# Splitting the FFN's reload of its stacked operand `stk` into two halves, each with its own landing semaphore, and issuing the loads earlier

A Trainium2 kernel in raw Bass, reviewed for correctness before it was run.

## The reference

~~~python
import numpy as np
import jax
import jax.numpy as jnp
def _softmax(x, axis=-1):
    return jax.nn.softmax(x, axis=axis)
def _gelu(x):
    return jax.nn.gelu(x, approximate=True)
def _silu(x):
    return jax.nn.silu(x)
def _sigmoid(x):
    return jax.nn.sigmoid(x)
def _layernorm(x, axis=-1, eps=1e-05):
    m = jnp.mean(x, axis=axis, keepdims=True)
    v = jnp.var(x, axis=axis, keepdims=True)
    return (x - m) / jnp.sqrt(v + eps)
def _scatter_add(tgt, idx, src, axis=0):
    return tgt.at[idx].add(src)
def _segment_sum(src, seg, n):
    return jax.ops.segment_sum(src, seg, n)
kernel_name = 'mk_hybrid_d1_jaxref_r8_db9910'
def setup_inputs(seed: int=0):
    np.random.seed(seed)
    _w = jnp.asarray
    def _L0_attn_a_setup():
        import jax, jax.numpy as jnp
        import numpy as np
        D_MODEL = 256
        NUM_HEADS = 16
        DK = D_MODEL // NUM_HEADS
        key = jax.random.key(seed)
        kx, kq, kk, kv, ko = jax.random.split(key, 5)
        s = 1.0 / np.sqrt(D_MODEL)
        return {'x': jax.random.normal(kx, (4, 256, D_MODEL), dtype=jnp.float32), 'Wq': jax.random.normal(kq, (D_MODEL, D_MODEL), dtype=jnp.float32) * s, 'Wk': jax.random.normal(kk, (D_MODEL, D_MODEL), dtype=jnp.float32) * s, 'Wv': jax.random.normal(kv, (D_MODEL, D_MODEL), dtype=jnp.float32) * s, 'Wo': jax.random.normal(ko, (D_MODEL, D_MODEL), dtype=jnp.float32) * s}
    _L0_attn_a_in = _L0_attn_a_setup()
    def _L0_attn_b_setup():
        import jax, jax.numpy as jnp
        import numpy as np
        B, L, H, NH = (2, 256, 256, 16)
        K = H // NH
        EPS = 1e-05
        SCALE = K ** (-0.5)
        def _gla(q, k, v, g):
            def step(S, xs):
                q_t, k_t, v_t, g_t = xs
                S = jnp.exp(g_t)[:, :, None] * S + k_t[:, :, None] * v_t[:, None, :]
                o_t = jnp.einsum('bk,bkv->bv', q_t, S)
                return (S, o_t)
            S0 = jnp.zeros((q.shape[0], q.shape[2], v.shape[2]), dtype=q.dtype)
            xs = (jnp.swapaxes(q, 0, 1), jnp.swapaxes(k, 0, 1), jnp.swapaxes(v, 0, 1), jnp.swapaxes(g, 0, 1))
            _, o = jax.lax.scan(step, S0, xs)
            return jnp.swapaxes(o, 0, 1)
        key = jax.random.key(seed)
        k0, k1, k2, k3, k4 = jax.random.split(key, 5)
        std = 0.02
        return {'hidden_states': jax.random.normal(k0, (B, L, H), dtype=jnp.float32), 'Wq': jax.random.normal(k1, (K, H), dtype=jnp.float32) * std, 'Wk': jax.random.normal(k2, (K, H), dtype=jnp.float32) * std, 'Wog': jax.random.normal(k3, (H, H), dtype=jnp.float32) * std, 'Wig': jax.random.normal(k4, (H, H), dtype=jnp.float32) * std, 'g_weight': jnp.ones((H,), dtype=jnp.float32)}
    _L0_attn_b_in = _L0_attn_b_setup()
    def _L0_ffn_setup():
        import jax, jax.numpy as jnp
        import numpy as np
        HIDDEN = 256
        INTER = 1024
        COMPRESSION = 128.9
        def _n_ctrl(out_size, in_size):
            return max(16, int(out_size * in_size / COMPRESSION))
        def _catmull_rom_grid(n_ctrl, n_samples):
            t = np.linspace(0.0, n_ctrl - 1.0, n_samples, dtype=np.float64)
            i = np.clip(np.floor(t).astype(np.int64), 0, n_ctrl - 2)
            f = (t - i).astype(np.float32)
            idx = np.stack([np.clip(i + k, 0, n_ctrl - 1) for k in (-1, 0, 1, 2)], axis=0)
            return (jnp.asarray(idx.astype(np.int32)), jnp.asarray(f))
        def spline_reconstruct(control_points, out_size, in_size):
            n = out_size * in_size
            idx, f = _catmull_rom_grid(control_points.shape[0], n)
            p0, p1, p2, p3 = (control_points[idx[0]], control_points[idx[1]], control_points[idx[2]], control_points[idx[3]])
            f2 = f * f
            f3 = f2 * f
            w = 0.5 * (2.0 * p1 + (p2 - p0) * f + (2.0 * p0 - 5.0 * p1 + 4.0 * p2 - p3) * f2 + (3.0 * p1 - p0 - 3.0 * p2 + p3) * f3)
            return w.reshape(out_size, in_size)
        key = jax.random.key(seed)
        k0, k1, k2, k3 = jax.random.split(key, 4)
        hidden_states = jax.random.normal(k0, (4, 256, HIDDEN), dtype=jnp.float32)
        gate_cp = jax.random.normal(k1, (_n_ctrl(INTER, HIDDEN),), dtype=jnp.float32) * 0.02
        up_cp = jax.random.normal(k2, (_n_ctrl(INTER, HIDDEN),), dtype=jnp.float32) * 0.02
        down_cp = jax.random.normal(k3, (_n_ctrl(HIDDEN, INTER),), dtype=jnp.float32) * 0.02
        return {'hidden_states': hidden_states, 'gate_cp': gate_cp, 'up_cp': up_cp, 'down_cp': down_cp}
    _L0_ffn_in = _L0_ffn_setup()
    _d = {'L0_attn_a_x': _L0_attn_a_in['x'], 'L0_attn_a_Wq': _L0_attn_a_in['Wq'], 'L0_attn_a_Wk': _L0_attn_a_in['Wk'], 'L0_attn_a_Wv': _L0_attn_a_in['Wv'], 'L0_attn_a_Wo': _L0_attn_a_in['Wo'], 'L0_attn_b_Wq': _L0_attn_b_in['Wq'], 'L0_attn_b_Wk': _L0_attn_b_in['Wk'], 'L0_attn_b_Wog': _L0_attn_b_in['Wog'], 'L0_attn_b_Wig': _L0_attn_b_in['Wig'], 'L0_attn_b_g_weight': _L0_attn_b_in['g_weight'], 'L0_ffn_gate_cp': _L0_ffn_in['gate_cp'], 'L0_ffn_up_cp': _L0_ffn_in['up_cp'], 'L0_ffn_down_cp': _L0_ffn_in['down_cp']}
    _x0 = _d['L0_attn_a_x']
    _d['L0_attn_a_x'] = jax.random.normal(jax.random.fold_in(jax.random.key(seed), 1), (16, 256, 256), dtype=_x0.dtype)
    del _x0
    return _d
def reference(L0_attn_a_x, L0_attn_a_Wq, L0_attn_a_Wk, L0_attn_a_Wv, L0_attn_a_Wo, L0_attn_b_Wq, L0_attn_b_Wk, L0_attn_b_Wog, L0_attn_b_Wig, L0_attn_b_g_weight, L0_ffn_gate_cp, L0_ffn_up_cp, L0_ffn_down_cp):
    def _L0_attn_a_ref(x, Wq, Wk, Wv, Wo):
        import jax, jax.numpy as jnp
        import numpy as np
        D_MODEL = 256
        NUM_HEADS = 16
        DK = D_MODEL // NUM_HEADS
        B, S, D = x.shape
        H, dk = (NUM_HEADS, DK)
        q = (x @ Wq.T).reshape(B, S, H, dk).transpose(0, 2, 1, 3)
        k = (x @ Wk.T).reshape(B, S, H, dk).transpose(0, 2, 1, 3)
        v = (x @ Wv.T).reshape(B, S, H, dk).transpose(0, 2, 1, 3)
        scores = jnp.einsum('bhqd,bhkd->bhqk', q, k) / jnp.sqrt(jnp.float32(dk))
        causal = jnp.tril(jnp.ones((S, S), dtype=bool))
        scores = jnp.where(causal, scores, jnp.finfo(scores.dtype).min)
        probs = jax.nn.softmax(scores, axis=-1)
        attn = jnp.einsum('bhqk,bhkd->bhqd', probs, v)
        attn = attn.transpose(0, 2, 1, 3).reshape(B, S, D)
        return attn @ Wo.T
    def _L0_attn_b_ref(hidden_states, Wq, Wk, Wog, Wig, g_weight):
        import jax, jax.numpy as jnp
        import numpy as np
        B, L, H, NH = (2, 256, 256, 16)
        K = H // NH
        EPS = 1e-05
        SCALE = K ** (-0.5)
        def _gla(q, k, v, g):
            def step(S, xs):
                q_t, k_t, v_t, g_t = xs
                S = jnp.exp(g_t)[:, :, None] * S + k_t[:, :, None] * v_t[:, None, :]
                o_t = jnp.einsum('bk,bkv->bv', q_t, S)
                return (S, o_t)
            S0 = jnp.zeros((q.shape[0], q.shape[2], v.shape[2]), dtype=q.dtype)
            xs = (jnp.swapaxes(q, 0, 1), jnp.swapaxes(k, 0, 1), jnp.swapaxes(v, 0, 1), jnp.swapaxes(g, 0, 1))
            _, o = jax.lax.scan(step, S0, xs)
            return jnp.swapaxes(o, 0, 1)
        x = hidden_states
        q = x @ Wq.T
        k_sig = jax.nn.sigmoid(x @ Wk.T)
        q = jax.nn.silu(q) * SCALE
        gf = jax.nn.log_sigmoid(-k_sig)
        o = _gla(q, k_sig, x, gf)
        go = o @ Wog.T + x @ Wig.T
        rms = o * jax.lax.rsqrt(jnp.mean(o * o, axis=-1, keepdims=True) + EPS) * g_weight
        return rms * go * jax.nn.sigmoid(go)
    def _L0_ffn_ref(hidden_states, gate_cp, up_cp, down_cp):
        import jax, jax.numpy as jnp
        import numpy as np
        HIDDEN = 256
        INTER = 1024
        COMPRESSION = 128.9
        def _n_ctrl(out_size, in_size):
            return max(16, int(out_size * in_size / COMPRESSION))
        def _catmull_rom_grid(n_ctrl, n_samples):
            t = np.linspace(0.0, n_ctrl - 1.0, n_samples, dtype=np.float64)
            i = np.clip(np.floor(t).astype(np.int64), 0, n_ctrl - 2)
            f = (t - i).astype(np.float32)
            idx = np.stack([np.clip(i + k, 0, n_ctrl - 1) for k in (-1, 0, 1, 2)], axis=0)
            return (jnp.asarray(idx.astype(np.int32)), jnp.asarray(f))
        def spline_reconstruct(control_points, out_size, in_size):
            n = out_size * in_size
            idx, f = _catmull_rom_grid(control_points.shape[0], n)
            p0, p1, p2, p3 = (control_points[idx[0]], control_points[idx[1]], control_points[idx[2]], control_points[idx[3]])
            f2 = f * f
            f3 = f2 * f
            w = 0.5 * (2.0 * p1 + (p2 - p0) * f + (2.0 * p0 - 5.0 * p1 + 4.0 * p2 - p3) * f2 + (3.0 * p1 - p0 - 3.0 * p2 + p3) * f3)
            return w.reshape(out_size, in_size)
        gate_w = spline_reconstruct(gate_cp, INTER, HIDDEN)
        up_w = spline_reconstruct(up_cp, INTER, HIDDEN)
        down_w = spline_reconstruct(down_cp, HIDDEN, INTER)
        gate = jnp.einsum('bsh,ih->bsi', hidden_states, gate_w)
        up = jnp.einsum('bsh,ih->bsi', hidden_states, up_w)
        inter = jax.nn.silu(gate) * up
        return jnp.einsum('bsi,hi->bsh', inter, down_w)
    x = L0_attn_a_x
    x = x + _L0_attn_a_ref(_layernorm(x, axis=-1), L0_attn_a_Wq, L0_attn_a_Wk, L0_attn_a_Wv, L0_attn_a_Wo)
    x = x + _L0_ffn_ref(_layernorm(x, axis=-1), L0_ffn_gate_cp, L0_ffn_up_cp, L0_ffn_down_cp)
    x = x + _L0_attn_b_ref(_layernorm(x, axis=-1), L0_attn_b_Wq, L0_attn_b_Wk, L0_attn_b_Wog, L0_attn_b_Wig, L0_attn_b_g_weight)
    x = x + _L0_ffn_ref(_layernorm(x, axis=-1), L0_ffn_gate_cp, L0_ffn_up_cp, L0_ffn_down_cp)
    return x
_drawn_inputs = setup_inputs
def setup_inputs(seed=0):
    import zlib
    import numpy as np
    out = dict(_drawn_inputs(seed))
    spreads = {'L0_attn_b_g_weight': (1.0, 0.2)}
    factors = {'L0_attn_b_Wog': 2.934}
    for name, (base, spread) in spreads.items():
        noise = np.random.default_rng([zlib.crc32(name.encode()), seed]).standard_normal(out[name].shape)
        drawn = base * np.exp(spread * noise) if base else spread * noise
        out[name] = jnp.asarray(drawn.astype(out[name].dtype))
    for name, factor in factors.items():
        out[name] = (out[name] * factor).astype(out[name].dtype)
    return out
~~~

## The kernel before

This version passed the check below.

Parts that the change does not touch are left out, as marked.

~~~python
from contextlib import ExitStack
import numpy as np
import concourse.bass as bass
from concourse import mybir
ACT = mybir.ActivationFunctionType
ALU = mybir.AluOpType
AX = mybir.AxisListType
F32 = mybir.dt.float32
F32R = mybir.dt.float32r
BF16 = mybir.dt.bfloat16
P = 128
B = 16
S = 256
D = 256
NT = B * S // P
TB = S // P
CT = D // P
H = 16
DK = D // H
HH = 8
NP = H // 2
EPS = 1e-5
NEG = -3.0e38
INTER = 1024
MT = INTER // P
N_CTRL = 2033
WIN = 6
FRONT = 2
BACK = 3
N_CP = FRONT + N_CTRL + BACK
NF = 42
NFX = 3 * NF
NB = 14
FSTEP = P + 1
FROWS = 3 * FSTEP
KG = 16
GROUPS = (0, 16, 32, 64, 96)
CROSS = 48
NEAR = (64, 96)
GR = 112
AM = 3 * P
GROW = 2.0 ** 60
BIG = 3.0e38
LEAD = 2
LAG = 4
BEHIND = 3
WDN = D + 4
HALF = 64
K_S = 3 * DK
K_ST = K_S + 2
PR = HH // 2
# ... lines 52 to 55 left out
def spline_features():
# ... lines 57 to 65 left out
    ]
    rows = np.arange(n) // D
    base = 127 * (rows // 64) + 2 * (rows % 64) - FRONT
    phi = np.zeros((n, WIN))
    for k in range(4):
# ... lines 71 to 113 left out
def build(nc, x, a_wq, a_wk, a_wv, a_wo, b_wq, b_wk, b_wog, b_wig, g_weight, cpw_in, psi_in, feat_in, mom_in,
          starts, out):
    outer = ExitStack()
    with outer:
        def sb(name, shape, dt, where=outer):
            return where.enter_context(nc.sbuf_tensor(name, shape, dt))
        sems = {}
        def sem(name):
            sems[name] = outer.enter_context(nc.semaphore(name))
            return sems[name]
        bank = [outer.enter_context(nc.psum_tensor(f"bank{n}", [P, 512], F32)) for n in range(4)]
        pair_a = outer.enter_context(nc.psum_tensor("pair_a", [P, 2, 512], F32))
        pair_b = outer.enter_context(nc.psum_tensor("pair_b", [P, 2, 512], F32))
# ... lines 127 to 129 left out
        X = sb("X", [P, NT, D], F32)
# ... lines 131 to 144 left out
        quarter = sb("quarter", [P, 1], F32)
        cst = sb("cst", [NFX, 2, MT, P], F32R)
        wd_hi = sb("wd_hi", [P, MT, D], F32R)
        wd_lo = sb("wd_lo", [P, MT, D], F32R)
# ... lines 149 to 167 left out
        with ExitStack() as at:
# ... lines 169 to 180 left out
            V = sb("V", [P, 2, TB, H, 32], F32, at)
# ... lines 182 to 190 left out
        with ExitStack() as ft:
            stk = sb("stk", [P, 2, MT, 2 * S], F32R, ft)
            xr = sb("xr", [P, 2 * TB, D], F32, ft)
            fs = sb("fs", [P, 2, 3, 2 * S], F32R, ft)
# ... lines 195 to 220 left out
        wdx = nc.dram_tensor("wdx", [INTER + 1, D], F32, kind="Internal").ap()
        fx = nc.dram_tensor("fx", [2, 3 * FROWS + P, 2 * S], F32, kind="Internal").ap()
# ... lines 223 to 233 left out
        s_ident = sem("ident_made")
        s_const = sem("constants_made")
        s_ones, s_stack = sem("first_stack_rows_set"), sem("stack_rows_set")
        s_prep_ps, s_prep_hi, s_prep_lo = sem("prep_turned"), sem("prep_high"), sem("prep_low")
        s_gc, s_gload = sem("gla_constants_made"), sem("gla_constants_loaded")
        per = {}
        def counted(name, n):
            s = sem(name)
            per[s.name] = n
            return s
        a_bn, a_mv, a_ve = counted("a_bn", 2), counted("a_mv", 2), counted("a_ve", 1)
        a_xn = counted("a_xn", 2)
        a_xl = counted("a_xl", 1)
        a_qkl = counted("a_qkl", 2)
        a_mx = counted("a_mx", NP)
        a_m = counted("a_m", 4)
        a_mh, a_ml = counted("a_mh", 2), counted("a_ml", 2)
        a_rd, a_at = counted("a_rd", 2), counted("a_at", 2)
        a_atl = counted("a_atl", 1)
        a_res = counted("a_res", 1)
        by_dve = [a_bn, a_mv, a_ve, a_xn, a_xl, a_qkl, a_mx, a_m, a_mh, a_ml, a_rd, a_at, a_atl, a_res]
        a_rs, a_pm = counted("a_rs", 1), counted("a_pm", NP)
        by_pool = [a_rs, a_pm]
        a_xh, a_qkh = counted("a_xh", 1), counted("a_qkh", 2)
        a_v, a_e = counted("a_v", 1), counted("a_e", NP)
        a_o, a_ath = counted("a_o", 2), counted("a_ath", 1)
        by_act = [a_xh, a_qkh, a_v, a_e, a_o, a_ath]
        a_xT, a_qkp, a_vp = counted("a_xT", 1), counted("a_qkp", 2), counted("a_vp", 1)
        a_sp, a_mT, a_stp = counted("a_sp", NP), counted("a_mT", 2), counted("a_stp", NP)
        a_pv, a_ot, a_atT, a_y = counted("a_pv", NP), counted("a_ot", 2), counted("a_atT", 1), counted("a_y", 1)
        by_pe = [a_xT, a_qkp, a_vp, a_sp, a_mT, a_stp, a_pv, a_ot, a_atT, a_y]
        N_STACK = 6
        a_stk = [counted(f"a_stk{h}", 16 * N_STACK) for h in range(2)]
        a_md = [counted(f"a_md{h}", 64) for h in range(2)]
        passed_dve, passed_pool = sem("passed_dve"), sem("passed_pool")
        passed_act, passed_sp = sem("passed_act"), sem("passed_sp")
        s_out = sem("out_stored")
        def ffn_semaphores():
            f = Signals()
            def own(n, count):
                return counted(f"f_{n}", count)
            f.bn, f.mv, f.nm, f.ve = own("bn", 4), own("mv", 4), own("nm", 1), own("ve", 1)
            f.xl, f.ml = own("xl", CT), own("ml", 1)
            f.up, f.il, f.res = own("up", MT), own("il", MT), own("res", 2)
            f.dve = [f.bn, f.mv, f.nm, f.ve, f.xl, f.ml, f.up, f.il, f.res]
            f.rs, f.mr = own("rs", 1), own("mr", 1)
            f.pool = [f.rs, f.mr]
            f.xn, f.xh, f.mh = own("xn", 4), own("xh", CT), own("mh", 1)
            f.si, f.ih = own("si", MT), own("ih", MT)
            f.act = [f.xn, f.xh, f.mh, f.si, f.ih]
            f.xT, f.mp = own("xT", CT), own("mp", 1)
            f.gp, f.upp, f.dp = own("gp", MT), own("upp", MT), own("dp", MT + 1)
            f.pe = [f.xT, f.mp, f.gp, f.upp, f.dp]
            f.xw, f.mw, f.ld = own("xw", 64), own("mw", 32), own("ld", 16 * MT)
            f.sp = [f.xw, f.mw, f.ld]
            return f
        f_ = ffn_semaphores()
        def gla_semaphores():
            f = Signals()
            def own(n, count=1):
                return counted(f"g_{n}", count)
            f.bn, f.mv, f.nm, f.ve, f.xl = own("bn", 2), own("mv", 2), own("nm"), own("ve"), own("xl")
            f.sf, f.rc, f.sb, f.qd, f.kd = own("sf"), own("rc", 2), own("sb"), own("qd"), own("kd")
            f.am, f.vs = own("am"), own("vs")
            f.dve = [f.bn, f.mv, f.nm, f.ve, f.xl, f.sf, f.rc, f.sb, f.qd, f.kd, f.am, f.vs]
            f.rs, f.mr = own("rs"), own("mr")
            f.rr, f.mu, f.res = own("rr"), own("mu", 2), own("res")
            f.pool = [f.rs, f.mr, f.rr, f.mu, f.res]
            f.xn, f.xh, f.gh, f.qs, f.kt, f.ks = own("xn", 2), own("xh"), own("gh"), own("qs"), own("kt"), own("ks")
            f.dt, f.de = own("dt"), own("de")
            f.wh, f.sq, f.rm, f.gs = own("wh"), own("sq", 2), own("rm", 2), own("gs")
            f.act = [f.xn, f.xh, f.gh, f.qs, f.kt, f.ks, f.dt, f.de, f.wh, f.sq, f.rm, f.gs]
            f.xT, f.qk, f.xw, f.ap, f.gi, f.o = own("xT"), own("qk"), own("xw"), own("ap"), own("gi"), own("o", 2)
            f.pe = [f.xT, f.qk, f.xw, f.ap, f.gi, f.o]
            return f
        g_ = gla_semaphores()
        def lead(eng, owned):
            for s in owned:
                eng.sem_inc(s, LEAD * per[s.name])
        def upto(s, b, k):
            return per[s.name] * (b + LEAD) + k
        def mm3(pe, dst, l_hi, l_lo, r_hi, r_lo, first, last):
            pe.matmul(dst, l_hi, r_hi, start=first, stop=False)
            pe.matmul(dst, l_hi, r_lo, start=False, stop=False)
            return pe.matmul(dst, l_lo, r_hi, start=False, stop=last)
        x_t = x.rearrange("b (t p) c -> p (b t) c", p=P)
        out_t = out.rearrange("b (t p) c -> p (b t) c", p=P)
        bank_y4 = bank_y[:, :].rearrange("p (t h w) -> p t h w", t=TB, h=HH)
        def run_periods(eng, period):
            period(0, 0, 0, prev=False)
            for b in range(1, B - 3):
                period(b, b // 2, b % 2)
            period(B - 3, B // 2 - 2, 1, nxt3=False)
            period(B - 2, B // 2 - 1, 0, nxt2=False, nxt3=False)
            period(B - 1, B // 2 - 1, 1, nxt=False, nxt2=False, nxt3=False)
        PAIRS = B // 2
        READY = (4, 7, 10)
        def group(n, after):
            return READY.index(n - after) if n - after in READY else None
        def run_pairs(period):
            def run(eng):
                period(0, 0, prev=False)
                with eng.Fori(0, PAIRS // 2 - 2) as j:
                    period(2 * j + 1, 1)
                    period(2 * j + 2, 0)
                period(PAIRS - 3, 1, nxt3=False)
                period(PAIRS - 2, 0, nxt2=False, nxt3=False)
                period(PAIRS - 1, 1, nxt=False, nxt2=False, nxt3=False)
# ... lines 342 to 357 left out
        def stack_rows(eng, u, h, r):
            for a in range(2):
                src = slice(HALF * a, HALF * a + HALF)
                rows = slice(HALF * a + DK * r, HALF * a + DK * r + DK)
                slots = slice(2 * r, 2 * r + 2) if r < 2 else slice(0, 4, 3)
                to, of = stack[rows, u, h].bitcast(F32), stage[src, h, slots, :].bitcast(F32)
                if r < 2:
                    to, of = to.rearrange("p i k s -> p i (k s)"), of.rearrange("p k s -> p (k s)")
# ... lines 366 to 374 left out
        def _(sp):
# ... lines 376 to 403 left out
                        for n in range(2):
                            max_row(sp, 0, 0, 0, n)
                    sp.wait_ge(a_qkh, upto(a_qkh, b, h + 1))
                    sp.wait_ge(a_qkl, upto(a_qkl, b, h + 1))
                    for r in range(2):
                        stack_rows(sp, b, h, r)
            sp.dma_start(cpw[:, :, :, :].rearrange("p w m k -> p (w m k)"), cpw_in).then_inc(s_cp, 16)
            sp.dma_start(flat[:, 14 * D:14 * D + MT * NF * WIN], psi_in).then_inc(s_cp, 16)
            sp.dma_start(mom[:, :, :], mom_in).then_inc(s_mom, 16)
            def store_down():
                sp.wait_ge(s_wdn, 5)
                sp.dma_start(wdx[0:INTER].rearrange("(n p) d -> p n d", p=P),
                             wdn[:, :, :, 0:D].rearrange("p q h d -> p (q h) d")).then_inc(s_wdx, 16)
                sp.dma_start(wdx[INTER:INTER + 1], wdn[0:1, 0, 0, 0:D]).then_inc(s_wdx, 16)
            def load_down(groups):
                sp.wait_ge(s_wdx, 32)
                for k in groups:
                    sp.dma_start(wd_lo[8 * k:8 * k + 8, :, :].bitcast(F32),
                                 wdx[64 * k + 1:64 * k + 65].rearrange("(m j) d -> j m d", j=8)).then_inc(s_wd, 16)
            def period(b, j, u, prev=True, nxt=True, nxt2=True, nxt3=True):
                if b < B - 4:
                    ahead = bass.ds(TB * (b + 4), TB)
                    sp.dma_start(X[:, ahead, :], x_t[:, ahead, :]).then_inc(s_x[3], 16)
                max_rows(b, u, 1)
                if nxt2:
                    stack_half(b + 2, u, 0)
                if nxt and not nxt2:
                    load_down(range(KG // 2))
                if nxt:
                    max_rows(b + 1, 1 - u, 0)
                if nxt2:
                    stack_half(b + 2, u, 1)
                if b in (1, 2):
                    sp.wait_ge(s_zero, 1)
                    sp.dma_start(copies[b - 1, :, D, :].rearrange("v (p k) -> v p k", k=32),
                                 zeros[48 * (b - 1):48 * b, :]).then_inc(s_zeros, 16)
                if b == 3:
                    sp.wait_ge(s_c, 24)
                    sp.dma_start(feat.rearrange("p r c -> p (r c)"), feat_in).then_inc(s_feat, 16)
                if b == 8:
                    store_down()
                if nxt and not nxt2:
                    f1_write_x(0, 0)
                    f1_write_moments(0, 0)
                    load_down(range(KG // 2, KG))
            copies = fx[:, 0:3 * FROWS, :].rearrange("u (v q) t -> u v q t", q=FROWS)
            def ffn(base, store, first):
                def write(u, slot, at, n, landed):
                    sp.dma_start(copies[u, 0:2, at:at + n, :].rearrange("v p t -> p v t"),
                                 fs[0:n, :, slot, :].bitcast(F32)).then_inc(landed, 16)
                    sp.dma_start(copies[u, 2, at:at + n, :], fs[0:n, 0, slot, :].bitcast(F32)).then_inc(landed, 16)
                def write_x(g, u):
                    sp.wait_ge(f_.xl, upto(f_.xl, base + g, CT))
                    sp.wait_ge(f_.ld, upto(f_.ld, base + g - 2, 16 * MT))
                    for c in range(CT):
                        write(u, c, P * c, P, f_.xw)
                def write_moments(g, u):
                    sp.wait_ge(f_.ml, upto(f_.ml, base + g, 1))
                    write(u, CT, 2 + 2 * FSTEP, P - 2, f_.mw)
                def read(g, u):
                    sp.wait_ge(f_.xw, upto(f_.xw, base + g, 64))
                    sp.wait_ge(f_.mw, upto(f_.mw, base + g, 32))
                    sp.wait_ge(f_.upp, upto(f_.upp, base + g - 1, 1))
                    for m in range(MT):
                        at = 2 + KG * m
                        rows = fx[u, at:at + 9 * FSTEP, :].rearrange("(r q) t -> r q t", q=FSTEP)[:, 0:NB, :]
                        sp.dma_start(stk[0:NFX, u, m, :].bitcast(F32), rows).then_inc(f_.ld, 16)
                def period(g, u, prev=True, nxt=True, nxt2=True, nxt3=True):
                    if nxt2 and prev:
                        write_x(g + 2, u)
                    if nxt:
                        read(g + 1, 1 - u)
                    if prev:
                        store(g - 1)
                    else:
                        first()
                    if nxt2:
                        write_moments(g + 2, u)
                return write_x, write_moments, read, run_pairs(period)
            def store(g):
                sp.wait_ge(f_.res, upto(f_.res, g + PAIRS, 2))
                sp.dma_start(out_t[:, bass.ds(2 * TB * g, 2 * TB), :],
                             X[:, bass.ds(2 * TB * g, 2 * TB), :]).then_inc(s_out, 16)
            def load_gla_constants():
                sp.wait_ge(a_res, upto(a_res, B - 1, 1))
                sp.dma_start(gw_row[:, :], g_weight.rearrange("(o c) -> o c", o=1).to_broadcast([P, D])
                             ).then_inc(s_gload, 16)
                sp.dma_start(win[:, :, :], starts).then_inc(s_gload, 16)
            f1_write_x, f1_write_moments, f1_read, run_f1 = ffn(0, lambda g: None, load_gla_constants)
            f2_write_x, f2_write_moments, f2_read, run_f2 = ffn(PAIRS, store, lambda: None)
            run_periods(sp, period)
            f1_write_x(1, 1)
            sp.wait_ge(s_zeros, 32)
            sp.wait_ge(a_stp, upto(a_stp, B - 2, NP))
            f1_read(0, 0)
            f1_write_moments(1, 1)
            f1_write_x(2, 0)
            sp.wait_ge(a_stp, upto(a_stp, B - 1, NP))
            run_f1(sp)
            f2_write_x(0, 0)
            f2_write_moments(0, 0)
            f2_read(0, 0)
            f2_write_x(1, 1)
            f2_write_moments(1, 1)
            f2_write_x(2, 0)
            run_f2(sp)
            for h in range(2):
                sp.wait_ge(f_.res, upto(f_.res, 2 * PAIRS - 1, h + 1))
                tok = slice(TB * (B - 2 + h), TB * (B - 1 + h))
                sp.dma_start(out_t[:, tok, :], X[:, tok, :]).then_inc(s_out, 16)
            sp.wait_ge(s_out, 16 * (PAIRS + 1))
        @block.gpsimd
        def _(pool):
            pool.memset(ident[:, :], 0.0).then_inc(s_ident, 1)
            pool.wait_ge(s_ident, 1)
            pool.affine_select(out=ident[:, :], in_=ident[:, :], compare_op=ALU.not_equal, fill=1.0, base=0,
                               pattern=[[-1, P]], channel_multiplier=1).then_inc(s_ident, 1)
            pool.wait_ge(s_ident, 2)
            pool.tensor_copy(ident16[:, :], ident[:, :]).then_inc(s_ident, 1)
            pool.memset(half_neg[:, :], -0.5).then_inc(s_const, 1)
            lead(pool, by_pool + f_.pool + g_.pool)
            def ones_rows(u, a):
                rows = slice(HALF * a + 2 * DK, HALF * a + HALF)
                pool.memset(stack[rows, u, :, :, 1].bitcast(F32), 1.0).then_inc(s_stack, 1)
                pool.wait_ge(s_stack, 2 * u + a)
            def rstd(b, u):
                pool.wait_ge(a_ve, upto(a_ve, b, 1))
                pool.tensor_tensor(rs[:, u, :], ve[:, u, :], half_neg[:, 0:TB], ALU.pow).then_inc(a_rs, 1)
            def mask(b, p):
                pool.wait_ge(a_e, upto(a_e, b, p + 1))
                pool.sem_inc(passed_pool, 1)
                diag = prob[:, p % 4, :, 0:2 * P].rearrange("p h (t q) -> p h t q", t=2)
                pool.affine_select(out=diag, in_=diag, compare_op=ALU.is_ge, fill=0.0, base=0,
                                   pattern=[[0, 2], [0, 2], [1, P]], channel_multiplier=-1).then_inc(a_pm, 1)
            def factor_piece(n):
                w, k = divmod(n, 8)
                if n == 0:
                    pool.wait_ge(s_cp, 32)
                    pool.wait_ge(s_prep_ps, 7)
                else:
                    pool.wait_ge(s_c, n)
                if k < 4:
                    m = slice(2 * k, 2 * k + 2)
                    pool.tensor_tensor(prod[:, m], psi[:, m], cpw[:, w, m].rearrange("p m (o k) -> p m o k", o=1)
                                       .to_broadcast([P, 2, NF, WIN]), ALU.mult).then_inc(s_c, 1)
                elif k < 6:
                    m = slice(4 * (k - 4), 4 * (k - 4) + 4)
                    pool.tensor_tensor(prod[:, m, :, 0:3], prod[:, m, :, 0:3], prod[:, m, :, 3:6],
                                       ALU.add).then_inc(s_c, 1)
                elif k == 6:
                    pool.tensor_tensor(prod[:, :, :, 0], prod[:, :, :, 0], prod[:, :, :, 1], ALU.add).then_inc(s_c, 1)
                else:
                    dst = cx[:, w, :, 0].bitcast(F32) if w < 2 else cd[:, :, :]
                    pool.tensor_tensor(dst, prod[:, :, :, 0], prod[:, :, :, 2], ALU.add).then_inc(s_c, 1)
            def low_factors(w):
                pool.wait_ge(s_ch, w + 1)
                pool.tensor_tensor(cx[:, w, :, 2], cx[:, w, :, 0].bitcast(F32), cx[:, w, :, 1].bitcast(F32),
                                   ALU.subtract).then_inc(s_c, 1)
# ... lines 562 to 662 left out
        def _(pe):
# ... lines 664 to 706 left out
            def scores(b, u, p, both=False):
# ... lines 708 to 712 left out
                for t, at_col in ((1, 0), (0, S)):
                    for n in range(2):
                        rows = slice(HALF * n, HALF * n + K_S)
                        pe.matmul(dst[:, n, at_col:at_col + S], stack[rows, u, h, p % PR, 0, P * t:P * t + P],
                                  stack[rows, u, h, p % PR, 1, :], start=(t == 1), stop=False,
                                  tile_position=(HALF * n, 0))
                return dst
            def hide_future(dst):
                for half in range(2):
                    for n in range(2):
                        rows = slice(HALF * n, HALF * n + HALF)
                        blocks = dst[:, n, P:3 * P].rearrange("p (b k) -> p b k", b=2)
                        keys = ident16[rows, rows].rearrange("p (o k) -> p o k", o=1).to_broadcast([HALF, 2, HALF])
                        i = pe.matmul(blocks[:, :, HALF * half:HALF * half + HALF], causal_neg[rows, n, half, :],
                                      keys, start=False, stop=half == 1, tile_position=(HALF * n, 0))
                i.then_inc(a_sp, 1)
            def turn_max(b, h):
# ... lines 730 to 733 left out
            def shifted(b, u, p):
# ... lines 735 to 738 left out
                for t, at_col in ((1, 0), (0, S)):
                    for n in range(2):
                        rows = slice(HALF * n, HALF * n + K_ST)
                        i = pe.matmul(pair_a[:, n, at_col:at_col + S], stack[rows, u, h, p % PR, 1, P * t:P * t + P],
                                      stack[rows, u, h, p % PR, 0, :], start=True, stop=True,
                                      tile_position=(HALF * n, 0))
                i.then_inc(a_stp, 1)
# ... lines 746 to 782 left out
            def turn_factors(n):
                w, half = divmod(n, 2)
                pe.wait_ge(s_c, 25 + w)
                for k in range(4):
                    i = pe.transpose(factor_bank[n % 2][0:NFX, P * k:P * k + P],
                                     cx[:, w, 4 * half + k].rearrange("p c f -> p (c f)").bitcast(F32), ident[:, :])
                i.then_inc(s_ct, 1)
            def turn_down(half):
                for k in range(4):
                    i = pe.transpose(factor_bank[half][0:NF, P * k:P * k + P], cd[:, 4 * half + k, :], ident[:, :])
                i.then_inc(s_ct, 1)
            def down_rows(n):
                half, c = divmod(n, 2)
                if n == 0:
                    pe.wait_ge(s_feat, 16)
                    pe.wait_ge(s_ce, 6)
                for k in range(4):
                    i = pe.matmul(factor_bank[n % 2][:, P * k:P * k + P], feat[:, 4 * half + k, P * c:P * c + P],
                                  cdT[:, 4 * half + k, :], start=True, stop=True)
                i.then_inc(s_ct, 1)
            pe.wait_ge(s_ident, 3)
# ... lines 804 to 910 left out
                            turn_max(b + 1, 0)
                    if p == 6:
                        if nxt:
                            pe.wait_ge(a_v, upto(a_v, b + 1, 1))
                        else:
                            pe.wait_ge(a_at, upto(a_at, b - 1, 2))
                        turn_o(b, 0)
                    if p == 7 and prev:
                        if nxt2:
                            pe.wait_ge(a_qkl, upto(a_qkl, b + 2, 2))
                        elif nxt:
                            pe.wait_ge(f_.ml, upto(f_.ml, 0, 1))
                        pe.wait_ge(a_res, upto(a_res, b - 2, 1))
                        proj_out(b - 1)
                    if not nxt:
                        if p == 0:
                            pe.wait_ge(a_mx, upto(a_mx, B - 1, NP))
                        if p in (1, 5):
                            if p == 5:
                                pe.wait_ge(f_.ml, upto(f_.ml, 1, 1))
                            for c in range(CT):
                                f1_turn(1 + p // 4, c, pair_b[:, c, :])
                        if p == 3:
                            f1_moments(1, pair_b[:, 0, :])
            run_attention = period
            def ffn(base, ahead, tail, first):
                def turn_in(g, c, dst):
                    pe.wait_ge(f_.xn, upto(f_.xn, base + g, 4))
                    for t in range(2 * TB):
                        i = pe.transpose(dst[:, P * t:P * t + P], xr[:, t, P * c:P * c + P],
                                         ident[:, :])
                    i.then_inc(f_.xT, 1)
                def moments(g, dst):
                    pe.wait_ge(s_moml, 1)
                    pe.wait_ge(f_.xl, upto(f_.xl, base + g, CT))
                    for c in range(CT):
                        i = mm3(pe, dst[:, :], mom_hi[:, c, :], mom_lo[:, c, :], fs[:, 0, c, :], fs[:, 1, c, :],
                                c == 0, c == CT - 1)
                    i.then_inc(f_.mp, 1)
                def down(g, m):
                    pe.wait_ge(f_.il, upto(f_.il, base + g, m + 1))
                    for t in range(2 * TB):
                        if m == 0 and t % TB == 0:
                            pe.wait_ge(f_.res, upto(f_.res, base + g - 1, 1 + t // TB))
                        tok = slice(P * t, P * t + P)
                        dst = (bank_o, bank_y)[t // TB][:, D * (t % TB):D * (t % TB) + D]
                        i = mm3(pe, dst, in_hi[:, m % LAG, tok], in_lo[:, m % LAG, tok], wd_hi[:, m, :], wd_lo[:, m, :],
                                m == 0 and t % TB == 0, m == MT - 1 and t % TB == TB - 1)
                        if m == MT - 1 and t == TB - 1:
                            i.then_inc(f_.dp, 1)
                    i.then_inc(f_.dp, 1)
                def period(g, u, prev=True, nxt=True, nxt2=True, nxt3=True):
                    for m in range(MT):
                        if m == 0:
                            pe.wait_ge(f_.ld, upto(f_.ld, base + g, 16 * MT))
                        pe.wait_ge(f_.si, upto(f_.si, base + g, m - 1))
                        pe.matmul(pair_a[:, m % 2, :], cst[:, 0, m, :], stk[0:NFX, u, m, :], start=True,
                                  stop=True).then_inc(f_.gp, 1)
                        pe.wait_ge(f_.up, upto(f_.up, base + g, m - 1))
                        pe.matmul(pair_b[:, m % 2, :], cst[:, 1, m, :], stk[0:NFX, u, m, :], start=True,
                                  stop=True).then_inc(f_.upp, 1)
                        if not prev:
                            first(m)
                        if m == BEHIND and nxt2:
                            moments(g + 2, bank_t)
                        if m == MT - 1 and nxt3:
                            pe.wait_ge(f_.ml, upto(f_.ml, base + g + 2, 1))
                            turn_in(g + 3, 0, bank_t)
                            turn_in(g + 3, 1, bank_p)
                        if m >= BEHIND or prev:
                            down(g if m >= BEHIND else g - 1, (m - BEHIND) % MT)
                        if nxt and not nxt2:
                            ahead(m)
                        if not nxt:
                            tail(m)
                def run():
                    run_pairs(period)(pe)
                    for m in range(MT - BEHIND, MT):
                        down(PAIRS - 1, m)
                return turn_in, moments, run
            def g_turn(n, u, dst=bank_t):
                pe.wait_ge(g_.xn, upto(g_.xn, n, 2))
                pe.wait_ge(g_.xl, upto(g_.xl, n - 1, 1))
                for c in range(CT):
                    for t in range(TB):
                        i = pe.transpose(dst[:, S * c + P * t:S * c + P * t + P], gx[u][:, t, P * c:P * c + P],
                                         ident[:, :])
                i.then_inc(g_.xT, 1)
            def g_project(n, u):
                pe.wait_ge(g_.xl, upto(g_.xl, n, 1))
                pe.wait_ge(g_.qs, upto(g_.qs, n - 1, 1))
                pe.wait_ge(g_.kt, upto(g_.kt, n - 1, 1))
                for w in range(2):
                    for c in range(CT):
                        i = mm3(pe, bank_p[0:GR, S * w:S * w + S], wqk_hi[:, w, c, :], wqk_lo[:, w, c, :],
                                gT_hi[:, u, c, :], gT_lo[:, u, c, :], c == 0, c == CT - 1)
                i.then_inc(g_.qk, 1)
            def g_products(n):
                pe.wait_ge(g_.kd, upto(g_.kd, n, 1))
                pe.wait_ge(g_.qd, upto(g_.qd, n, 1))
                pe.wait_ge(g_.am, upto(g_.am, n - 1, 1))
                for at, rows, k, q in ((0, GR, 0, 0), (P, CROSS, 0, 1), (2 * P, GR, 1, 1)):
                    k, q = slice(P * k, P * k + P), slice(P * q, P * q + P)
                    i = pe.matmul(pair_a[:, 0, at:at + P], qk[0:rows, 1, k], qk[0:rows, 0, q], start=True, stop=True)
                i.then_inc(g_.ap, 1)
            def g_values(n, u):
                pe.wait_ge(g_.xl, upto(g_.xl, n, 1))
                pe.wait_ge(g_.wh, upto(g_.wh, n - 1, 1))
                for t in range(TB):
                    for c in range(CT):
                        tok = slice(P * t, P * t + P)
                        i = mm3(pe, pair_a[:, 1, D * t:D * t + D], gT_hi[:, u, c, tok], gT_lo[:, u, c, tok],
                                wog[0][:, c, :], wog[1][:, c, :], c == 0, c == CT - 1)
                i.then_inc(g_.xw, 1)
            def g_gate_in(n, u):
                pe.wait_ge(g_.rm, upto(g_.rm, n - 2, 2))
# ... lines 1027 to 1114 left out
        def _(act):
# ... lines 1116 to 1168 left out
            def store_factors(n):
                w, half = divmod(n, 2)
                act.wait_ge(s_ct, n + 1)
                act.activation(cst[:, w, 4 * half:4 * half + 4, :],
                               factor_bank[n % 2][0:NFX, :].rearrange("p (m k) -> p m k", m=4), ACT.Copy).then_inc(s_ce, 1)
            def store_down(half):
                act.wait_ge(s_ct, 5 + half)
                act.activation(cdT[:, 4 * half:4 * half + 4, :],
                               factor_bank[half][0:NF, :].rearrange("p (m k) -> p m k", m=4),
                               ACT.Copy).then_inc(s_ce, 1)
            def spread_rows(n):
                half, c = divmod(n, 2)
                blocks = slice(4 * half, 4 * half + 4)
                act.wait_ge(s_ct, 7 + n)
                src = factor_bank[n % 2][:, :].rearrange("p (m k j) -> p m k j", m=4, j=8)
# ... lines 1184 to 1191 left out
            def high_down(n):
                act.wait_ge(s_wd, 256)
                rows = slice(2 * n, 2 * n + 2)
                act.activation(wd_hi[:, rows, :], wd_lo[:, rows, :].bitcast(F32), ACT.Copy).then_inc(s_wdh, 1)
            def high_stack(b, h):
                act.wait_ge(a_qkh, upto(a_qkh, b, h + 1))
# ... lines 1198 to 1275 left out
            def ffn(base, ahead, tail, first):
# ... lines 1277 to 1283 left out
                def high_x(g, c, src):
                    act.wait_ge(f_.xT, upto(f_.xT, base + g, c + 1))
                    act.wait_ge(f_.xw, upto(f_.xw, base + g - 1, 64))
                    act.activation(fs[:, 0, c, :], src[:, :], ACT.Copy).then_inc(f_.xh, 1)
                def high_moments(g, src):
                    act.wait_ge(f_.mp, upto(f_.mp, base + g, 1))
                    act.wait_ge(f_.mw, upto(f_.mw, base + g - 1, 32))
                    act.activation(fs[:, 0, CT, :], src[:, :], ACT.Copy).then_inc(f_.mh, 1)
                def silu(g, m):
# ... lines 1293 to 1354 left out
            def g_decays(n, u):
                act.wait_ge(g_.dt, upto(g_.dt, n, 1))
                for rows, cut in (((0, 32), P), ((32, CROSS), 0), ((NEAR[0], GR), 64)):
                    to, of = dec[rows[0]:rows[1], u], dt[rows[0]:rows[1]]
                    if cut:
                        to, of = (v.rearrange("p (w s) -> p w s", s=cut)[:, :, 1:] for v in (to, of))
                    i = act.activation(to, of, ACT.Copy, bias=0.5, scale=-0.5)
                i.then_inc(g_.de, 1)
            def g_high_values(n, u):
                act.wait_ge(g_.xw, upto(g_.xw, n, 1))
                act.wait_ge(g_.o, upto(g_.o, n - 2, 2))
                act.activation(val[:, u, :, D:2 * D], pair_a[:, 1, :].rearrange("p (t c) -> p t c", t=TB),
# ... lines 1367 to 1451 left out
        def _(dve):
# ... lines 1453 to 1630 left out
            def low_down(n):
                dve.wait_ge(s_wdh, n + 1)
                rows = slice(2 * n, 2 * n + 2)
                dve.tensor_tensor(wd_lo[:, rows, :], wd_lo[:, rows, :].bitcast(F32), wd_hi[:, rows, :].bitcast(F32),
                                  ALU.subtract).then_inc(s_wdl, 1)
            def ffn(base, ahead, tail, first):
# ... lines 1637 to 1660 left out
                def gated(g, m):
                    dve.wait_ge(f_.upp, upto(f_.upp, base + g, m + 1))
                    dve.wait_ge(f_.si, upto(f_.si, base + g, m + 1))
                    dve.wait_ge(f_.ih, upto(f_.ih, base + g, m - 1))
# ... lines 1665 to 1819 left out
def kernel(**inputs):
# ... lines 1821 to 1830 left out
    for n, name in enumerate(("gate", "up", "down")):
        cps[n, FRONT:FRONT + N_CTRL] = inputs[f"L0_ffn_{name}_cp"]
    rows = np.stack([spline_rows(m) % INTER for m in range(MT)], axis=1)
    first = 127 * (rows // 64) + 2 * (rows % 64)
    points = cps[:, first[:, :, None] + np.arange(WIN)]
    arrays["control_points"] = np.ascontiguousarray(points.transpose(1, 0, 2, 3).reshape(P, 3 * MT * WIN))
# ... lines 1837 to 1839 left out
    args = [nc.dram_tensor(n, a.shape, mybir.dt.from_np(a.dtype), kind="ExternalInput").ap()
            for n, a in arrays.items()]
    result = nc.dram_tensor("result", (B, S, D), F32, kind="ExternalOutput").ap()
# ... lines 1843 to 1845 left out
~~~

## The change

Each FFN group reads eight strided blocks of `fx` into one of the two `stk` buffers. The change splits this load into blocks 0-3 and blocks 4-7, with a landing semaphore `f_.ld[half]` for each. The first half of group g+2 can then be fetched during group g, as soon as four of that group's up-projections are done, and the second half follows in the next period. TensorE waits for each half only at the block where it first needs it, so the loads should hide behind more of the matmul work.

~~~diff
--- before.py
+++ after.py
@@ -283,10 +283,11 @@
             f.act = [f.xn, f.xh, f.mh, f.si, f.ih]
             f.xT, f.mp = own("xT", CT), own("mp", 1)
             f.gp, f.upp, f.dp = own("gp", MT), own("upp", MT), own("dp", MT + 1)
             f.pe = [f.xT, f.mp, f.gp, f.upp, f.dp]
-            f.xw, f.mw, f.ld = own("xw", 64), own("mw", 32), own("ld", 16 * MT)
-            f.sp = [f.xw, f.mw, f.ld]
+            f.xw, f.mw = own("xw", 64), own("mw", 32)
+            f.ld = [own(f"ld{half}", 8 * MT) for half in range(2)]
+            f.sp = [f.xw, f.mw] + f.ld
             return f
         f_ = ffn_semaphores()
         def gla_semaphores():
             f = Signals()
@@ -453,33 +454,35 @@
                                  fs[0:n, :, slot, :].bitcast(F32)).then_inc(landed, 16)
                     sp.dma_start(copies[u, 2, at:at + n, :], fs[0:n, 0, slot, :].bitcast(F32)).then_inc(landed, 16)
                 def write_x(g, u):
                     sp.wait_ge(f_.xl, upto(f_.xl, base + g, CT))
-                    sp.wait_ge(f_.ld, upto(f_.ld, base + g - 2, 16 * MT))
+                    for half in range(2):
+                        sp.wait_ge(f_.ld[half], upto(f_.ld[half], base + g - 2, 8 * MT))
                     for c in range(CT):
                         write(u, c, P * c, P, f_.xw)
                 def write_moments(g, u):
                     sp.wait_ge(f_.ml, upto(f_.ml, base + g, 1))
                     write(u, CT, 2 + 2 * FSTEP, P - 2, f_.mw)
-                def read(g, u):
+                def read(g, u, half):
                     sp.wait_ge(f_.xw, upto(f_.xw, base + g, 64))
                     sp.wait_ge(f_.mw, upto(f_.mw, base + g, 32))
-                    sp.wait_ge(f_.upp, upto(f_.upp, base + g - 1, 1))
-                    for m in range(MT):
+                    sp.wait_ge(f_.upp, upto(f_.upp, base + g - 2, MT // 2 * (half + 1)))
+                    for m in range(MT // 2 * half, MT // 2 * (half + 1)):
                         at = 2 + KG * m
                         rows = fx[u, at:at + 9 * FSTEP, :].rearrange("(r q) t -> r q t", q=FSTEP)[:, 0:NB, :]
-                        sp.dma_start(stk[0:NFX, u, m, :].bitcast(F32), rows).then_inc(f_.ld, 16)
+                        sp.dma_start(stk[0:NFX, u, m, :].bitcast(F32), rows).then_inc(f_.ld[half], 16)
                 def period(g, u, prev=True, nxt=True, nxt2=True, nxt3=True):
                     if nxt2 and prev:
                         write_x(g + 2, u)
-                    if nxt:
-                        read(g + 1, 1 - u)
+                    if nxt and prev:
+                        read(g + 1, 1 - u, 1)
                     if prev:
                         store(g - 1)
                     else:
                         first()
                     if nxt2:
                         write_moments(g + 2, u)
+                        read(g + 2, u, 0)
                 return write_x, write_moments, read, run_pairs(period)
             def store(g):
                 sp.wait_ge(f_.res, upto(f_.res, g + PAIRS, 2))
                 sp.dma_start(out_t[:, bass.ds(2 * TB * g, 2 * TB), :],
@@ -494,18 +497,24 @@
             run_periods(sp, period)
             f1_write_x(1, 1)
             sp.wait_ge(s_zeros, 32)
             sp.wait_ge(a_stp, upto(a_stp, B - 2, NP))
-            f1_read(0, 0)
+            for half in range(2):
+                f1_read(0, 0, half)
             f1_write_moments(1, 1)
             f1_write_x(2, 0)
             sp.wait_ge(a_stp, upto(a_stp, B - 1, NP))
+            for half in range(2):
+                f1_read(1, 1, half)
             run_f1(sp)
             f2_write_x(0, 0)
             f2_write_moments(0, 0)
-            f2_read(0, 0)
+            for half in range(2):
+                f2_read(0, 0, half)
             f2_write_x(1, 1)
             f2_write_moments(1, 1)
+            for half in range(2):
+                f2_read(1, 1, half)
             f2_write_x(2, 0)
             run_f2(sp)
             for h in range(2):
                 sp.wait_ge(f_.res, upto(f_.res, 2 * PAIRS - 1, h + 1))
@@ -960,10 +969,11 @@
                             i.then_inc(f_.dp, 1)
                     i.then_inc(f_.dp, 1)
                 def period(g, u, prev=True, nxt=True, nxt2=True, nxt3=True):
                     for m in range(MT):
-                        if m == 0:
-                            pe.wait_ge(f_.ld, upto(f_.ld, base + g, 16 * MT))
+                        if m % (MT // 2) == 0:
+                            landed = f_.ld[m // (MT // 2)]
+                            pe.wait_ge(landed, upto(landed, base + g, 8 * MT))
                         pe.wait_ge(f_.si, upto(f_.si, base + g, m - 1))
                         pe.matmul(pair_a[:, m % 2, :], cst[:, 0, m, :], stk[0:NFX, u, m, :], start=True,
                                   stop=True).then_inc(f_.gp, 1)
                         pe.wait_ge(f_.up, upto(f_.up, base + g, m - 1))
~~~

## The check

The check is the build for the chip, then a run in the instruction-level simulator with its race detector on. The run must end, and the outputs must be finite and agree with the reference within bounds. The ways it can end:

A. it passes
B. a data race: two accesses to the same memory (SBUF, PSUM or DRAM) that nothing orders, a PSUM bank conflict among them
C. a semaphore race: a wait that different increments can meet, or an increment or clear that is not ordered with a wait and can change what the wait sees
D. deadlock or hang: instructions wait on each other for ever, whether the build finds the cycle, the simulator stops, or the run times out
E. NaN or inf turns up in an output or on the way
F. wrong values: finite, but they differ from the reference by more than the check allows
G. a read of memory that was never written or still holds another tile's data, or an access out of bounds
H. the build refuses the kernel: no space, an operand or instruction that the hardware rules do not allow, or a check of the builder such as low-precision accumulation
I. the chip stops the program with an error

## The review, before the run

**Counts.** MT is 8, so a half is four DMAs of 16, which gives 64 = `8 * MT`. `f.sp` contains both new semaphores, so the lead is 128 each. Half 0 is read for groups 0 and 1 before the loop and for groups 2-7 in periods 0-5. Half 1 is read for groups 0 and 1 before the loop and for groups 2-7 in periods 1-6. Every half of every group is loaded once, in both FFN passes.

**Reuse of `stk`.** `read(g, u, half)` waits `upto(f_.upp, base + g - 2, MT // 2 * (half + 1))`. The last matmul of group g-2 that reads those four blocks has then completed. The gate matmul on the same block is earlier on the in-order TensorE. For g = 0 and 1 of the first pass the thresholds are 4, 8, 12 and 16, all covered by the lead of 16. Safe.

**Attention overlay.** `f1_read(1, 1, half)` still follows `sp.wait_ge(a_stp, upto(a_stp, B - 1, NP))`. Safe. `f2_read(1, 1, half)` now comes before `f2_write_x(2, 0)`. That could matter if GLA tensors shared `stk`'s space, which the shown code does not settle.

**`fx` in DRAM.** Reads wait for the full `xw` and `mw` of their group. `write_x(g+2)` waits for both `ld` halves of group g before overwriting. The scheme is right if those waits mean what they say.

**Deadlock.** `read(g+2, u, 0)` needs `upp(g, 4)`, produced at m = 3 of period g, and `mw(g+2)`, which follows the moments of that same m. `read(g+2, u, 1)` comes in period g+1 and needs `upp(g, 8)`. TensorE needs it only at m = 4 of period g+2. No cycle found.

**Shapes and numerics.** Access patterns, dtypes and arithmetic are unchanged. One extra semaphore fits.

**What orders successive loads on one semaphore.** This deserves the least trust. Before the change, `read(g)` waited for `upp(g-1, 1)`. That matmul came after TensorE's wait for all of `ld(g-1)`, so two groups' loads never shared `f_.ld` in flight. The new wait looks one group further back and loses that order.

For `ld[1]` inside the loop the order survives. `write_x(g+2, u)` waits `ld[1](g)` just before `read(g+1, 1-u, 1)` is issued.

For `ld[0]` it does not survive. `read(g+1, ·, 0)` is issued at the end of period g-1 and `read(g+2, ·, 0)` at the end of period g. The waits in between are:
- `ld(g)`
- `xl(g+2)`, `ml(g+2)`, `xw(g+1)`, `xw(g+2)`, `mw(g+1)`, `mw(g+2)`
- `upp(g-1, 8)`, `upp(g, 4)`
- the store's `res`

None depends on `ld[0](g+1)`, which TensorE first waits for at m = 0 of period g+1.

Numbers in the first pass: the lead is 128, group 0 brings `ld0` to 192 and group 1 to 256. Period 0 then issues `read(2, 0, 0)`, worth up to 320, with nothing waiting for 256. TensorE's wait for group 1 is 64·3 + 64 = 256. Three landed DMAs of group 1 plus 16 counts from group 2 also give 192 + 48 + 16 = 256. The fourth block of `stk[:, 1]` could still be in flight.

SP's own wait in `write_x(3, 1)` is also 256, after SP has issued increments to 320. It could let `fx[1]` be overwritten under an unfinished read.

In the second pass `f2_read(1, 1, half)` precedes `f2_write_x(2, 0)`, which holds the wait for `ld` of group 0. There both halves have the fault.

A shared queue does not help. The Trainium skill's "DMA: Bandwidth & Descriptors" says completion is not FIFO per issuing engine, and that two in-flight DMAs on one semaphore can satisfy the earlier wait with the later one's increments. The loads are nearly a period apart, so simulated values would probably be right. A detector that works from ordering should still object.

Chances: A 0.17, B 0.08, C 0.67, D 0.02, E 0.01, F 0.02, G 0.01, H 0.01, I 0.01.

Forecast: C

## The result

The version failed with a semaphore race.

~~~text
SemaphoreRace: PE (I-15005) waits for semaphore $196 f_ld0 >= 256, which can be met by SP (I-648) (incremented it to 208), SP (I-649) (incremented it to 224), SP (I-650) (incremented it to 240), SP (I-651) (incremented it to 256) and also by SP (I-668) (incremented it to 272), SP (I-669) (incremented it to 288), SP (I-670) (incremented it to 304), SP (I-671) (incremented it to 320): on hardware the wait may pass after either.
~~~

## The repair

A later version passed the same check. Against the failing version:

~~~diff
--- before.py
+++ after.py
@@ -279,20 +279,20 @@
             f.rs, f.mr = own("rs", 1), own("mr", 1)
             f.pool = [f.rs, f.mr]
             f.xn, f.xh, f.mh = own("xn", 4), own("xh", CT), own("mh", 1)
             f.si, f.ih = own("si", MT), own("ih", MT)
             f.act = [f.xn, f.xh, f.mh, f.si, f.ih]
             f.xT, f.mp = own("xT", CT), own("mp", 1)
             f.gp, f.upp, f.dp = own("gp", MT), own("upp", MT), own("dp", MT + 1)
             f.pe = [f.xT, f.mp, f.gp, f.upp, f.dp]
             f.xw, f.mw = own("xw", 64), own("mw", 32)
-            f.ld = [own(f"ld{half}", 8 * MT) for half in range(2)]
-            f.sp = [f.xw, f.mw] + f.ld
+            f.ld = [[own(f"ld{u}{half}", 4 * MT) for half in range(2)] for u in range(2)]
+            f.sp = [f.xw, f.mw] + f.ld[0] + f.ld[1]
             return f
         f_ = ffn_semaphores()
         def gla_semaphores():
             f = Signals()
             def own(n, count=1):
                 return counted(f"g_{n}", count)
             f.bn, f.mv, f.nm, f.ve, f.xl = own("bn", 2), own("mv", 2), own("nm"), own("ve"), own("xl")
             f.sf, f.rc, f.sb, f.qd, f.kd = own("sf"), own("rc", 2), own("sb"), own("qd"), own("kd")
             f.am, f.vs = own("am"), own("vs")
@@ -450,32 +450,34 @@
             copies = fx[:, 0:3 * FROWS, :].rearrange("u (v q) t -> u v q t", q=FROWS)
             def ffn(base, store, first):
                 def write(u, slot, at, n, landed):
                     sp.dma_start(copies[u, 0:2, at:at + n, :].rearrange("v p t -> p v t"),
                                  fs[0:n, :, slot, :].bitcast(F32)).then_inc(landed, 16)
                     sp.dma_start(copies[u, 2, at:at + n, :], fs[0:n, 0, slot, :].bitcast(F32)).then_inc(landed, 16)
                 def write_x(g, u):
                     sp.wait_ge(f_.xl, upto(f_.xl, base + g, CT))
                     for half in range(2):
-                        sp.wait_ge(f_.ld[half], upto(f_.ld[half], base + g - 2, 8 * MT))
+                        sp.sem_inc(passed_sp, 1)
+                        sp.wait_ge(f_.ld[u][half], upto(f_.ld[u][half], base + g - 2 - u, 8 * MT))
                     for c in range(CT):
                         write(u, c, P * c, P, f_.xw)
                 def write_moments(g, u):
                     sp.wait_ge(f_.ml, upto(f_.ml, base + g, 1))
                     write(u, CT, 2 + 2 * FSTEP, P - 2, f_.mw)
                 def read(g, u, half):
                     sp.wait_ge(f_.xw, upto(f_.xw, base + g, 64))
                     sp.wait_ge(f_.mw, upto(f_.mw, base + g, 32))
+                    sp.sem_inc(passed_sp, 1)
                     sp.wait_ge(f_.upp, upto(f_.upp, base + g - 2, MT // 2 * (half + 1)))
                     for m in range(MT // 2 * half, MT // 2 * (half + 1)):
                         at = 2 + KG * m
                         rows = fx[u, at:at + 9 * FSTEP, :].rearrange("(r q) t -> r q t", q=FSTEP)[:, 0:NB, :]
-                        sp.dma_start(stk[0:NFX, u, m, :].bitcast(F32), rows).then_inc(f_.ld[half], 16)
+                        sp.dma_start(stk[0:NFX, u, m, :].bitcast(F32), rows).then_inc(f_.ld[u][half], 16)
                 def period(g, u, prev=True, nxt=True, nxt2=True, nxt3=True):
                     if nxt2 and prev:
                         write_x(g + 2, u)
                     if nxt and prev:
                         read(g + 1, 1 - u, 1)
                     if prev:
                         store(g - 1)
                     else:
                         first()
@@ -965,20 +967,20 @@
                         dst = (bank_o, bank_y)[t // TB][:, D * (t % TB):D * (t % TB) + D]
                         i = mm3(pe, dst, in_hi[:, m % LAG, tok], in_lo[:, m % LAG, tok], wd_hi[:, m, :], wd_lo[:, m, :],
                                 m == 0 and t % TB == 0, m == MT - 1 and t % TB == TB - 1)
                         if m == MT - 1 and t == TB - 1:
                             i.then_inc(f_.dp, 1)
                     i.then_inc(f_.dp, 1)
                 def period(g, u, prev=True, nxt=True, nxt2=True, nxt3=True):
                     for m in range(MT):
                         if m % (MT // 2) == 0:
-                            landed = f_.ld[m // (MT // 2)]
-                            pe.wait_ge(landed, upto(landed, base + g, 8 * MT))
+                            landed = f_.ld[u][m // (MT // 2)]
+                            pe.wait_ge(landed, upto(landed, base + g - u, 8 * MT))
                         pe.wait_ge(f_.si, upto(f_.si, base + g, m - 1))
                         pe.matmul(pair_a[:, m % 2, :], cst[:, 0, m, :], stk[0:NFX, u, m, :], start=True,
                                   stop=True).then_inc(f_.gp, 1)
                         pe.wait_ge(f_.up, upto(f_.up, base + g, m - 1))
                         pe.matmul(pair_b[:, m % 2, :], cst[:, 1, m, :], stk[0:NFX, u, m, :], start=True,
                                   stop=True).then_inc(f_.upp, 1)
                         if not prev:
                             first(m)
                         if m == BEHIND and nxt2:
~~~

## Which parts matter

Each of these was run through the same check:

- only the part of the repair at lines 468 to 468 (from `sp.wait_ge(f_.upp, upto(f_.upp, base + g - 2, MT // 2 * (half + 1)))`) of the failing version: failed with a semaphore race, as before
- the repair without its part at lines 468 to 468 (from `sp.wait_ge(f_.upp, upto(f_.upp, base + g - 2, MT // 2 * (half + 1)))`) of the failing version: passed the check

## Why

**The fault.** The two semaphores were made one per half:

`f.ld = [own(f"ld{half}", 8 * MT) for half in range(2)]`

Each still counts the loads of every group, into both `stk` buffers. At the same time `read` changed its gate from `upto(f_.upp, base + g - 1, 1)` to `upto(f_.upp, base + g - 2, MT // 2 * (half + 1))`.

The old gate did two jobs. It freed the buffer. It also held back the loads of group g until TensorE had run the first up-projection of group g-1, which follows TensorE's wait for all of group g-1's loads. So two groups' increments were never open together on `f_.ld`. The new gate looks at group g-2, because that group last used the same buffer. It says nothing about group g-1, which counts on the same semaphore.

**The numbers.** A half is four DMAs of 16, so 64 per group, and the lead is 2 · 64 = 128. In the first pass group 0 brings `f_ld0` to 192. Group 1 brings it from 208 to 256, which are the values the message gives for I-648 to I-651. Group 2 brings it from 272 to 320, the values of I-668 to I-671. TensorE's wait for group 1 is 64 · (1 + 2) + 64 = 256.

Group 2's half 0 is issued by `read(g + 2, u, 0)` at the end of period 0, after `upp(0, 4)`, `xw(2)` and `mw(2)`. None of these needs group 1's loads. TensorE's wait for 256 can therefore be met with increments of group 2 as well as those of group 1, which are the two sets the message names.

By reading, the same gap stands elsewhere (not run):
- SP's wait for 256 on `f_ld0` in `write_x(3, 1)`.
- Both halves at `f2_read(1, 1, half)`, which precedes `f2_write_x(2, 0)`, unless code left out here orders the moments of that group after TensorE's waits for the group before.
- `ld1` in `period(PAIRS - 2, 0, nxt2=False, nxt3=False)`, where `write_x` is skipped and nothing waits for group 6 before `read(7, 1, 1)`.

**The repair.** It gives each buffer and half its own semaphore, `f.ld[u][half]`. The next increments on it come from `read(g + 2, u, half)`. That read waits for four or eight up-projections of group g, which follow TensorE's wait for group g on that very semaphore. SP's own wait in `write_x(g + 2, u)` also comes earlier in SP's order. No wait can now be met by a later group's increments. Loads of neighbouring groups may still overlap, but on different semaphores. This is a cure, not a silencing.

The `4 * MT` and the `- u` keep the arithmetic right. Each semaphore gets 64 every second group, so `per` is 32 and the lead is 64. For group 1 on `ld[1]`, the wait is 32 · (1 - 1 + 2) + 64 = 128, which is the lead plus one load. The changed `f.sp` carries the four names on to the lead.

**What has nothing to do with it.** The `sp.sem_inc(passed_sp, 1)` put before the `upp` wait in `read`: alone it failed as before, and the repair without it passed. The similar line in `write_x` was never run by itself. No argument shown ties it to this race, but whether the check needs it is not settled. The other parts of the repair were not run separately. The tool gave one message, so nothing shows whether it would have named the other places.

## On a chip

It could do harm on a chip: TensorE could pass its wait while a block of `stk` is still in flight, and SP could overwrite a copy in `fx` that is still being read. The Trainium skill's "DMA: Bandwidth & Descriptors" reports stale reads on trn2 from two in-flight DMAs on one semaphore, and says HWDGE posts 16 - k counts at once; if the access patterns reach the instruction as written, a slowest dim of 9 against 126 partitions gives k = 9, so each later load adds 7 counts before any data lands. In the loop the gates of successive half-0 loads, `upp(g - 1, 4)` and `upp(g, 4)`, lie a period of TensorE apart, which makes the mix less likely there; the loads issued before the loops can lie closer, and no chip run is shown.

## The review in hindsight

The forecast was right. The deciding step was to ask what separated successive loads on one semaphore, not only what freed the buffer: "The new wait looks one group further back and loses that order." Listing every wait between the two issues and working 192 + 48 + 16 = 256 gave the tool's wait, its value and its two sets of increments.

There is one gap. "For `ld[1]` inside the loop the order survives" is right for the looped periods, but the review stops there. It rests on `write_x(g+2, u)` coming just before the read of half 1. That call is guarded by `if nxt2 and prev`, while the read is guarded by `if nxt and prev`. In the peeled period `PAIRS - 2` the read is issued and the `write_x` is not, so the cover is gone for groups 6 and 7. Going through the peeled calls in `run_pairs` as well would have shown this. It does not touch the forecast, and the tool did not name that place.

## What to carry to other kernels

When a prefetch is moved one round earlier, separate two questions: is the buffer free, and can a wait on the landing semaphore for the previous round be met by the new increments; it cannot if, before they are issued, all such waits have passed or the issuing engine itself has waited for all of that round's increments. An older wait often answers both, and a looser one may keep only the first. With loads into alternating buffers in flight together, check that each part in flight that is waited for on its own has its own semaphore, as the Trainium skill's "DMA: Bandwidth & Descriptors" asks. In the passing repair that is one per buffer and half: one per buffer would not do there, because half 1 of group g+2 can be issued before half 0 of that group has landed and before TensorE has passed its wait for that half 0. Then recompute leads and thresholds for the new rate.
